# A change to a kernel

A Trainium2 kernel in raw Bass. Each change is traced through the code before it is run; then its result is given, and at the end why.

## The inputs

The reference program's inputs, by name, type and shape:

~~~text
x: float32 [8, 512, 512]
ctx_1024: float32 [8, 120, 512]
g_xattn: float32 [1]
g_ffn: float32 [1]
L0_xattn_Wq: float32 [512, 512]
L0_xattn_bq: float32 [512]
L0_xattn_Wk: float32 [512, 512]
L0_xattn_bk: float32 [512]
L0_xattn_Wv: float32 [512, 512]
L0_xattn_bv: float32 [512]
L0_xattn_We: float32 [8, 512, 512]
L0_xattn_be: float32 [8, 512]
L0_xattn_Wo: float32 [512, 512]
L0_xattn_bo: float32 [512]
L0_ffn_w_gate: float32 [512, 8]
L0_ffn_w_expert: float32 [512, 512]
L0_ffn_b_expert: float32 [512]
~~~

## The kernel

This version passes the check below. Parts that the changes do not touch are left out, as marked.

~~~python
from contextlib import ExitStack
import concourse.bass as bass
from concourse import mybir
F32 = mybir.dt.float32
F32R = mybir.dt.float32r
F16 = mybir.dt.float16
BF16 = mybir.dt.bfloat16
U32 = mybir.dt.uint32
ALU = mybir.AluOpType
ACT = mybir.ActivationFunctionType
AX = mybir.AxisListType
P = 128
B, S, D = 8, 512, 512
SK = 120
H, DK = 16, 32
NE = 8
CAP = 100
NT = S // P
NK = D // P
HJ = P // DK
# ... lines 21 to 27 left out
GATE_SCALE = 64.0
# ... lines 29 to 34 left out
STACK = 3 * DK + 1
NW = 4
ACT_STACKS = ((2, 0), (2, 1))
STACK_DMAS = 3 * HJ - len(ACT_STACKS)
FAR = 1.0e6
def build(nc, x, ctx, g_xattn, g_ffn, Wq, bq, Wk, bk, Wv, bv, We, be, Wo, bo, w_gate, w_expert, b_expert, out):
    assert x.shape == (B, S, D) and ctx.shape == (B, SK, D) and H * DK == D
# ... lines 42 to 45 left out
    k_scratch = nc.dram_tensor("k_scratch", (B, 3 * DK, HJ, NK * SK), F16, kind="Internal").ap()
    with ExitStack() as st:
        def sb(name, shape, dt):
            return st.enter_context(nc.sbuf_tensor(name, shape, dt))
# ... lines 50 to 52 left out
        wqT_hi = sb("wqT_hi", [P, NK, D], F16)
        wqT_lo = sb("wqT_lo", [P, NK, D], F16)
        mixT_hi = sb("mixT_hi", [P, NK, D], F16)
        mixT_lo = sb("mixT_lo", [P, NK, D], F16)
        with nc.sbuf_tensor("wkT_hi", [P, NK, D], F16) as wkT_hi, nc.sbuf_tensor("wkT_lo", [P, NK, D], F16) as wkT_lo:
            pass
        v_all = sb("v_all", [SK, B, D], F32)
        k_hi = sb("k_hi", [P, B, NK, SK], F16)
        mix_bias = sb("mix_bias", [P, D], F32)
        ident = sb("ident", [P, P], F32)
        tri = sb("tri", [P, P], BF16)
        ones_bf = sb("ones_bf", [P, P], BF16)
        den_sel = sb("den_sel", [SK, NK, DK], F32)
        head_sel = sb("head_sel", [P, NK, P], F16)
        gate_sum = sb("gate_sum", [P, 2 * NE], F32)
        low_row = sb("low_row", [P, 1], F32)
        hi_sign = sb("hi_sign", [P, 1], F32)
        wg = sb("wg", [P, NK, NE], F32)
        wgc = sb("wgc", [P, NK, 2 * NE], F32)
# ... lines 72 to 78 stand in the diff
        std1 = sb("std1", [P, 3, NT], F32)
        bias_rows = sb("bias_rows", [3 * NK, P], F32)
        bias_cols = sb("bias_cols", [P, 3 * NK], F32)
        bias_unit = sb("bias_unit", [P, 3 * NK], F32)
        gates = sb("gates", [1, 2], F32)
        tanh_g = sb("tanh_g", [P, 2], F32)
# ... lines 85 to 87 left out
        be_hi = sb("be_hi", [P, NK], F16)
        be_lo = sb("be_lo", [P, NK], F16)
# ... lines 90 to 102 left out
        with ExitStack() as pro:
# ... lines 104 to 107 left out
            woT_hi = pb("woT_hi", [P, NK, D], F16)
            woT_lo = pb("woT_lo", [P, NK, D], F16)
            sum_hi = pb("sum_hi", [P, NK, D], F16)
            sum_lo = pb("sum_lo", [P, NK, D], F16)
# ... lines 112 to 116 left out
        attn_hi = sb("attn_hi", [P, NK, S], F16)
        attn_lo = sb("attn_lo", [P, NK, S], F16)
        rden = sb("rden", [P, S], F32)
        rden_hi = sb("rden_hi", [P, S], F16)
        rden_both = sb("rden_both", [P, S], F16)
        xn_hi = sb("xn_hi", [P, NK, NT, P], F16)
        xn_lo = sb("xn_lo", [P, NK, NT, P], F16)
        with ExitStack() as pro:
            ctx_raw = pb("ctx_raw", [SK, B, D], F32)
            ctxT_hi = pb("ctxT_hi", [P, NK, B * SK], F16)
            ctxT_lo = pb("ctxT_lo", [P, NK, B * SK], F16)
            k_lo = pb("k_lo", [P, B, NK, SK], F16)
            bv_bc = pb("bv_bc", [SK, D], F32)
        xn = sb("xn", [P, NT, D], F32)
        xnT_hi = sb("xnT_hi", [P, NK, S], F16)
        xnT_lo = sb("xnT_lo", [P, NK, S], F16)
        k_stack = sb("k_stack", [P, 2, HJ, NK * SK], F16)
        q_hi = sb("q_hi", [P, NK, S], F16)
        q_lo = sb("q_lo", [P, NK, S], F16)
        q_stack = sb("q_stack", [P, HJ, NK, S], F16)
        neg_max = sb("neg_max", [P, NT, HJ, NK], F32)
        shift = sb("shift", [H, S], F16)
# ... lines 139 to 168 left out
        ps = st.enter_context(nc.psum_tensor("ps", [P, 8, 512], F32))
        quad = ps[:, 0:4, :]
        num_b, den_b, g0_b, g1_b = (ps[:, i, :] for i in range(4, 8))
        pair_b = (g1_b, g0_b)
# ... lines 173 to 177 left out
        s_setv = sem("s_setv")
# ... lines 179 to 215 left out
        s_rec = sem("s_rec")
        s_rhi = sem("s_rhi")
        s_rlo = sem("s_rlo")
# ... lines 219 to 222 left out
        s_mix = sem("s_mix")
# ... lines 224 to 231 left out
        s_x2t = [[sem(f"s_x2t{part}{pair}") for part in ("h", "l")] for pair in range(2)]
        s_rowt = [[sem(f"s_rowt{part}{pair}") for part in ("h", "l")] for pair in range(2)]
        s_route = sem("s_route")
        s_sd1 = sem("s_sd1")
        s_mg = sem("s_mg")
        s_mgh = sem("s_mgh")
# ... lines 238 to 240 left out
        s_px = sem("s_px")
        s_pxe = sem("s_pxe")
        s_pat = sem("s_pat")
# ... lines 244 to 281 left out
        def unit(name, pe, needs=(), act=None, dve=None):
# ... lines 283 to 286 left out
            if late:
                bank = (4, 7, 6, 4, 7, 6)[i - late[0]]
                before = next(u["done"] for u in reversed(units) if u["bank_no"] == bank)
            else:
                bank, before = i % 8, units[i - 8]["done"] if i >= 8 else []
            units.append(dict(pe=pe, needs=list(needs), free=before, bank=ps[:, bank, :], bank_no=bank,
# ... lines 293 to 300 left out
        def pair_evac(hi, lo, view, scale):
            return dict(act=lambda e, b: e.activation(hi, view(b), ACT.Copy, scale=scale),
                        dve=lambda e, b: e.scalar_tensor_tensor(out=lo, in0=view(b), scalar=scale,
                                                                in1=hi, op0=ALU.mult, op1=ALU.subtract))
        def turn(src_of, n, cols, rows):
            def pe(e, b):
                for i in range(n):
                    ins = e.transpose(b[0:rows, i * cols:(i + 1) * cols], src_of(i), ident[0:cols, 0:cols])
# ... lines 309 to 322 left out
        def weight_units(name, whole=None, pair=None, scale=1.0):
            for i in range(NK):
                pe = turn(lambda k, i=i: slots[slot_of[name]][:, i, k * P:(k + 1) * P], NK, P, P)
                cols = slice(i * P, (i + 1) * P)
# ... lines 327 to 332 left out
        def products3(e, out_, a, b):
            steps = [(k, pa, pb_) for k in range(NK) for pa, pb_ in ((0, 0), (0, 1), (1, 0))]
            for i, (k, pa, pb_) in enumerate(steps):
                ins = e.matmul(out_, a(pa, k), b(pb_, k), start=(i == 0), stop=(i == len(steps) - 1))
            return ins
        def k_units(half, between=()):
            lo_b, hi_b = half * HALF, (half + 1) * HALF
            for g in range(NK):
# ... lines 341 to 344 left out
                unit(("k", half, g), pe,
# ... lines 346 to 349 left out
                     dve=lambda e, b, g=g: e.scalar_tensor_tensor(
                         out=k_lo[:, lo_b:hi_b, g, :], in0=b[:, 0:HALF * SK].rearrange("p (b s) -> p b s", s=SK),
                         scalar=bias_cols[:, NK + g:NK + g + 1], in1=k_hi[:, lo_b:hi_b, g, :],
                         op0=ALU.add, op1=ALU.subtract))
                if g < len(between):
                    between[g]()
        def v_unit(b_):
# ... lines 357 to 359 left out
            unit(("v", b_), pe,
                 needs_of(*[("wvT", k) for k in range(NK)], ("ctxT", b_)) + [(s_const, 16 * N_CONST)],
                 dve=lambda e, b: e.scalar_tensor_tensor(out=v_all[:, b_, :], in0=b[0:SK, :], scalar=1.0 / V_SCALE,
                                                          in1=bv_bc[:, :], op0=ALU.mult, op1=ALU.add))
        def be_unit():
# ... lines 365 to 369 left out
            def parts(e, b):
                e.tensor_scalar(be_col[:, :], b[:, 0:NK], 1.0 / NE, None, ALU.mult)
                return e.scalar_tensor_tensor(out=be_lo[:, :], in0=b[:, 0:NK], scalar=BIAS_SCALE / NE, in1=be_hi[:, :],
                                              op0=ALU.mult, op1=ALU.subtract)
            unit("be_col", col, [(s_const, 16 * N_CONST), (s_set, 4)],
                 act=lambda e, b: e.activation(be_hi[:, :], b[:, 0:NK], ACT.Copy, scale=BIAS_SCALE / NE), dve=parts)
        def gate_mean_unit():
# ... lines 377 to 381 left out
            unit("wg_mean", mean, needs_of("wg") + [(s_set, 4)],
                 dve=lambda e, b: e.scalar_tensor_tensor(
                     out=wgc[:, :, NE:2 * NE], in0=b[:, 0:NE].unsqueeze(1).to_broadcast([P, NK, NE]),
# ... lines 385 to 390 left out
        def gate_rows_unit():
            def pe(e, b):
                for i in range(NE):
                    ins = e.transpose(b[:, i * NK:(i + 1) * NK], wg_rows[:, :, i], ident[0:NK, 0:NK])
# ... lines 395 to 397 left out
        def gate_out_rows_unit():
            def pe(e, b):
                for n in range(NK):
                    ins = e.matmul(b[0:NE, :], wgc[:, n, NE:2 * NE], slots[slot_of["woT"]][:, n, :],
# ... lines 402 to 409 left out
        def gate_bias_unit():
            def pe(e, b):
                for o in range(NK):
                    e.matmul(b[0:2 * NE, 0:1], wog[:, o, :], be_col[:, o:o + 1], start=(o == 0), stop=False)
                for n in range(NK):
                    ins = e.matmul(b[0:2 * NE, 0:1], wgc[:, n, :], bias_cols[:, 2 * NK + n:2 * NK + n + 1],
# ... lines 416 to 419 left out
        def mix_units():
            def three(e, b, left, right):
                steps = [(o, i, j) for o in range(NK) for i, j in ((0, 0), (0, 1), (1, 0))]
                for n, (o, i, j) in enumerate(steps):
# ... lines 424 to 426 left out
            unit("mix_bias", lambda e, b: three(e, b, lambda i, o: (be_hi, be_lo)[i][:, o:o + 1].to_broadcast([P, P]), wo),
                 needs_of("be_col", *[("woT", k) for k in range(NK)]) + [(s_bo, 16)],
                 dve=lambda e, b: e.scalar_tensor_tensor(out=mix_bias[:, :], in0=b[:, :],
                                                         scalar=1.0 / (BIAS_SCALE * OUT_SCALE), in1=bo_bc[:, :],
                                                         op0=ALU.mult, op1=ALU.add))
            for k in range(NK):
                def pe(e, b, k=k):
                    return three(e, b, lambda i, o: (sum_hi, sum_lo)[i][:, o, k * P:(k + 1) * P], wo)
                unit(("mix", k), pe, needs_of(*[("woT", o) for o in range(NK)]) + [(s_sumh, 1), (s_suml, k + 1)]
                     + ([(s_qhi, 3 + k), (s_qlo, 3 + k)] if k < 2 else []),
                     act=lambda e, b, k=k: e.activation(mixT_hi[:, k, :], b, ACT.Copy, scale=mix_scale[:, 0:1]),
                     dve=lambda e, b, k=k: e.scalar_tensor_tensor(
                         out=mixT_lo[:, k, :], in0=b, scalar=mix_scale[:, 0:1], in1=mixT_hi[:, k, :],
                         op0=ALU.mult, op1=ALU.subtract))
# ... lines 441 to 447 left out
        def x_unit(t):
            cols = slice(t * P, (t + 1) * P)
            unit(("x", t), turn(lambda k: xn[:, t, k * P:(k + 1) * P], NK, P, P), consts + [(s_xn, t + 1)],
                 **pair_evac(xnT_hi[:, :, cols], xnT_lo[:, :, cols], lambda b: b.rearrange("p (k s) -> p k s", k=NK), 1.0))
# ... lines 452 to 485 left out
        last_turn = {n: 1 + max(i for i, u in enumerate(units) if u["done"] == made[(n, NK - 1)])
                     for n in ("wkT", "wvT", "wqT", "woT")}
        last_turn["woT"] = 1 + max(i for i, u in enumerate(units) if u["done"] == made["wogT"])
        CTX_TURNED = 1 + max(i for i, u in enumerate(units) if u["done"] == made[("ctxT", B - 1)])
# ... lines 490 to 518 left out
        def places_bank(b):
            return den_b if b == B - 1 else g1_b if b == B - 2 else g0_b
        def table_bank(b):
            return g0_b if b == B - 3 else g1_b
# ... lines 523 to 527 left out
        def _(e):
# ... lines 529 to 564 left out
            def turn_x(b):
                e.wait_ge(s_q, 4 * b)
                e.wait_ge(s_px, b)
                e.wait_ge(s_xhi, 4 * b)
                turn_rows(e, xnT_hi, xn_hi, s_xth)
                e.wait_ge(s_xlo, 4 * b)
                turn_rows(e, xnT_lo, xn_lo, s_xtl)
# ... lines 572 to 575 left out
            def turn_pairs(dst, src, ready, s_):
                for pair in range(2):
                    for part in range(2):
                        e.wait_ge(ready[part][0], ready[part][1] + 2 * pair + 2)
                        e.dma_start(dst[part][:, 8 * pair:8 * (pair + 1), :],
                                    src[part].rearrange("p x c -> p (x c)")[:, 8 * P * pair:8 * P * (pair + 1)],
                                    transpose=True).then_inc(s_[pair][part], 16)
            first_units_over(e)
            for r in range(-1, B):
                if ok(r + 1):
                    slot = (r + 1) % 2
                    e.wait_ge(s_sc, 4 * max(0, r))
                    load(k_stack[0:3 * DK, slot, :, :], k_scratch[r + 1], s_ks[slot])
# ... lines 589 to 603 left out
                if ok(r + 1):
                    e.wait_ge(s_sc, 4 * (r + 1))
                    e.wait_ge(s_qhi, 4 * (r + 2))
                    for part, src in ((0, q_hi), (2, q_hi), (1, q_lo)):
                        if part == 1:
                            e.wait_ge(s_qlo, 4 * (r + 2))
                        for j in range(HJ):
                            if (part, j) not in ACT_STACKS:
                                load(q_stack[part * DK:(part + 1) * DK, j, :, :], src[j * DK:(j + 1) * DK, :, :], s_rq)
                    e.wait_ge(s_sh, r + 2)
                    load(q_stack[3 * DK:STACK, :, :, :].rearrange("o j g s -> o (j g) s"),
# ... lines 615 to 628 left out
        def _(e):
            def mm(out_, a, b, start=True, stop=True, **kw):
                return e.matmul(out_, a, b, start=start, stop=stop, **kw)
            def prepare(_, i):
# ... lines 633 to 635 left out
                u["pe"](e, u["bank"]).then_inc(s_pt, 1)
# ... lines 637 to 639 left out
            def parts3(bank, a_hi, a_lo, b_hi, b_lo, hi_wait=None, lo_wait=None, steps_of=slice(None)):
                steps = [(a_hi(k), b(k), hi_wait, k) for k in range(NK) for b in (b_hi, b_lo)]
                steps += [(a_lo(k), b_hi(k), lo_wait, k) for k in range(NK)]
                for i, (a, b, wait, k) in list(enumerate(steps))[steps_of]:
                    if wait:
                        e.wait_ge(wait[0], wait[1] + k + 1)
                    ins = mm(bank, a, b, start=(i == 0), stop=(i == len(steps) - 1))
                return ins
            def scores(b, g):
                if g == 0:
                    e.wait_ge(s_setv, SETV - 2)
# ... lines 651 to 658 left out
                for j in range(HJ):
                    ins = mm(quad[0:SK, j, :], k_stack[0:STACK, b % 2, j, g * SK:(g + 1) * SK],
                             q_stack[0:STACK, j, g, :])
                ins.then_inc(s_sc, 1)
            def weight_sums(b, g):
# ... lines 664 to 669 left out
                for j in range(HJ):
                    row = slice(j * DK, (j + 1) * DK)
                    ins = mm(den_b[row, :], den_sel[:, g, :], probs[:, g % 2, j, :], start=(g == 0), stop=(g == NK - 1))
                if g == NK - 1:
                    ins.then_inc(s_den, 1)
            def value_sums(b, g):
                if g:
                    e.wait_ge(s_num, 4 * b + g)
                for j in range(HJ):
                    row = slice(j * DK, (j + 1) * DK)
                    col = g * P + j * DK
                    ins = mm(num_b[row, :], v_all[:, b, col:col + DK], probs[:, g % 2, j, :])
                ins.then_inc(s_val, 1)
            def values(b, g):
                weight_sums(b, g)
                value_sums(b, g)
            def gate_mix(b, _):
                if b == 0:
                    e.wait_ge(s_pxe, 2)
                    for s_, n in made["gateT"]:
                        e.wait_ge(s_, n)
                    for k in range(NK):
# ... lines 692 to 701 stand in the diff
                    first_units_over(e)
                e.wait_ge(s_xth, 16 * b)
                e.wait_ge(s_xtl, 16 * b)
# ... lines 705 to 720 stand in the diff
                    ins = mm(num_b[:, t * 2 * NE:(t + 1) * 2 * NE], partT[:, t * P:(t + 1) * P], gate_sum[:, :])
                ins.then_inc(s_lg, 1)
            def q_steps(b, g, steps_of):
                col = slice(g * P, (g + 1) * P)
                return parts3(pair_b[g % 2], lambda k: wqT_hi[:, k, col], lambda k: wqT_lo[:, k, col],
                              lambda k: xnT_hi[:, k, :], lambda k: xnT_lo[:, k, :], steps_of=steps_of)
            def q_begin(b, g):
# ... lines 728 to 732 left out
                    e.wait_ge(s_xtl, 16 * b)
                    if ok(b - 2):
                        e.wait_ge(s_x1, 4 * (b - 1) - 1)
                    if ok(b - 3):
                        e.wait_ge(s_tab, b - 2)
# ... lines 738 to 744 stand in the diff
                else:
                    e.wait_ge(s_qhi, 4 * b + g - 1)
                    e.wait_ge(s_qlo, 4 * b + g - 1)
                q_steps(b, g, slice(0, 6))
            def q_end(b, g):
                q_steps(b, g, slice(6, 3 * NK)).then_inc(s_q, 1)
            def q_tile(b, g):
                q_begin(b, g)
                q_end(b, g)
            def max_scores(b, g):
# ... lines 755 to 759 left out
                for t in range(NT):
                    for j in range(HJ):
                        row = slice(j * DK, (j + 1) * DK)
                        ins = mm(quad[:, j, t * SK:(t + 1) * SK], q_hi[row, g, t * P:(t + 1) * P], k_hi[row, b, g, :])
                ins.then_inc(s_ms, 1)
            def spread_rden(b, g):
                bank = (den_b, num_b)[g % 2]
                e.wait_ge(s_rhi, b + 1)
                e.wait_ge(s_rlo, b + 1)
# ... lines 769 to 772 left out
                mm(bank, head_sel[:, g, :], rden_both[:, :]).then_inc(s_bc, 1)
            def mix_steps(b, t, steps_of):
                tok = slice(t * P, (t + 1) * P)
                return parts3(pair_b[t % 2], lambda k: attn_hi[:, k, tok], lambda k: attn_lo[:, k, tok],
                              lambda k: mixT_hi[:, k, :], lambda k: mixT_lo[:, k, :],
                              (s_ahi, 4 * b), (s_alo, 4 * b), steps_of)
            def mix_begin(b, t):
# ... lines 780 to 784 left out
                        tail_bank_free(e, "mix", t)
                else:
                    e.wait_ge(s_x1, 4 * b + t - 1)
                mix_steps(b, t, slice(0, NK))
            def mix_middle(b, t):
                mix_steps(b, t, slice(NK, 2 * NK))
            def mix_high(b, t):
                mix_begin(b, t)
                mix_middle(b, t)
            def mix_low(b, t):
                mix_steps(b, t, slice(2 * NK, 3 * NK)).then_inc(s_mix, 1)
            def max_turn(b, _):
                e.wait_ge(s_mx, 4 * b + 4)
                if ok(b - 1):
                    e.wait_ge(s_at, 4 * (b - 1) + 3)
                for t in range(NT):
                    ins = e.transpose(den_b[0:H, t * P:(t + 1) * P], neg_max[:, t, :, :], ident[:, :])
                ins.then_inc(s_mt, 1)
            def places(b, _):
                e.wait_ge(s_ch, b + 1)
# ... lines 805 to 812 left out
                bank = places_bank(b)[:, 0:NT * NE]
                mm(bank, tri[:, :], ch, stop=False)
                mm(bank, ones_bf[:, :], base_cnt[:, b % 2, :, :].rearrange("p t e -> p (t e)"),
                   start=False).then_inc(s_pl, 1)
            def table_rows(b, _):
# ... lines 818 to 825 left out
                for t in range(NT):
                    ins = mm(table_bank(b)[0:CAP, 0:NW * NE], place_hot[:, t, :],
                             entry[:, t, :, :].rearrange("p w e -> p (w e)"), start=(t == 0), stop=(t == NT - 1))
                ins.then_inc(s_tb, 1)
            def late_unit(i):
                return prepare, 1, N_FIRST + i
            run([-1], [
                (q_tile, 1, 0), (route_x, 1, 0), (max_scores, 1, 0), (q_tile, 1, 1), (q_tile, 1, 2), (max_scores, 1, 1),
                (q_tile, 1, 3), (max_scores, 1, 2), late_unit(0), (max_scores, 1, 3), late_unit(1), (max_turn, 1, 0),
                late_unit(2), late_unit(3), (scores, 1, 0), late_unit(4), late_unit(5),
# ... lines 836 to 848 stand in the diff
                e.wait_ge(s_txn, x_ + 1)
                tail_bank_free(e, "row", x_)
                for k in range(NK):
                    ins = e.transpose(tail_bank("row", x_)[:, k * P:k * P + CAP], row_n[:, x_ % 4, k * P:(k + 1) * P],
                                      ident[0:CAP, 0:CAP])
                ins.then_inc(s_tt, 1)
            def expert3(bank, hi, lo):
                steps = [(hi(k), b(k)) for k in range(NK) for b in (lambda k: wqT_hi[:, k, :], lambda k: wqT_lo[:, k, :])]
                steps += [(lo(k), wqT_hi[:, k, :]) for k in range(NK)]
                for i, (a, b) in enumerate(steps):
                    ins = mm(bank, a, b, start=(i == 0), stop=(i == len(steps) - 1))
                return ins
            def row_product(_, x_):
# ... lines 862 to 865 left out
                if x_ < 4:
                    e.wait_ge(s_thi, x_ + 1)
                    e.wait_ge(s_tlo, x_ + 1)
                    tok = slice(x_ * P, (x_ + 1) * P)
                    hi, lo = (lambda k: xnT_hi[:, k, tok]), (lambda k: xnT_lo[:, k, tok])
                else:
# ... lines 872 to 874 left out
                    hi, lo = ((lambda k, a=a: a[:, (x_ - 4) * NK + k, :]) for a in row_turned)
                expert3(quad[:, x_ % 4, :], hi, lo).then_inc(s_tmm, 1)
            def last_product(_, t):
# ... lines 878 to 880 left out
                hi, lo = ((lambda k, a=a: a[:, t * NK + k, :]) for a in x2_turned)
                expert3(quad[:, t, :], hi, lo).then_inc(s_lm, 1)
            run([B - 1], [
                (logits, -1, 0), (scores, 0, 1), (values, 0, 0), (table_rows, -2, 0), (scores, 0, 2), (values, 0, 1),
                (places, -1, 0),
                (scores, 0, 3), (weight_sums, 0, 2), (table_rows, -1, 0), (weight_sums, 0, 3), (value_sums, 0, 2),
# ... lines 887 to 889 left out
                (mix_high, 0, 0), (mix_low, 0, 0), (mix_high, 0, 1), (mix_low, 0, 1), (route_attn, 0, 0),
                (mix_high, 0, 2), (mix_low, 0, 2), (logits, 0, 0), (mix_high, 0, 3), (mix_low, 0, 3),
                (row_product, 0, 2), (row_product, 0, 3), (row_product, 0, 4), (row_product, 0, 5), (row_product, 0, 6),
                (places, 0, 0), (row_product, 0, 7),
# ... lines 894 to 896 left out
        def _(e):
            def act(out_, in_, func=ACT.Copy, **kw):
                return e.activation(out_, in_, func, **kw)
            for i, b_ in enumerate((bq, bk, bo)):
                e.dma_start(bias_rows[i * NK:(i + 1) * NK, :], b_.rearrange("(t p) -> t p", p=P)).then_inc(s_bqk, 16)
            def store_k(half):
                for s_, n in last_k[half]:
                    e.wait_ge(s_, n)
                for part, src in enumerate((k_hi, k_hi, k_lo)):
                    for j in range(HJ):
                        bs = slice(half * HALF, (half + 1) * HALF)
                        e.dma_start(k_scratch[bs, part * DK:(part + 1) * DK, j, :].rearrange("b d s -> d b s"),
                                    src[j * DK:(j + 1) * DK, bs, :, :].rearrange("d b g s -> d b (g s)")
                                    ).then_inc(s_kst, 16)
            def prepare(_, i):
                u = units[i]
                if u["act"] is not None:
                    e.wait_ge(s_pt, i + 1)
                    u["act"](e, u["bank"]).then_inc(s_pa, 1)
            def x_hi(b, t):
# ... lines 917 to 940 left out
            def rden_high(b, _):
                e.wait_ge(s_rec, b + 1)
                e.wait_ge(s_bc, 4 * b)
                act(rden_hi[:, :], rden[:, :], scale=hi_sign[:, 0:1]).then_inc(s_rhi, 1)
# ... lines 945 to 948 left out
            def attn_high(b, g):
                e.wait_ge(s_at, 4 * b + g + 1)
                e.wait_ge(s_mix, 4 * b)
                e.wait_ge(s_pat, b)
                act(attn_hi[:, g, :], attn[:, g, :]).then_inc(s_ahi, 1)
            def exp(b, g):
# ... lines 955 to 958 left out
                act(probs[:, g % 2, :, :], quad[0:SK, :, :], ACT.Exp,
                    scale=1.0 / (QK_SCALE * QK_SCALE * float(DK) ** 0.5)).then_inc(s_ex, 1)
            def q_high(b, g):
# ... lines 962 to 965 left out
            def stack_q(b, i):
                part, j = ACT_STACKS[i]
                e.wait_ge(s_qhi, 4 * b + 4)
                e.wait_ge(s_sc, 4 * b)
                act(q_stack[part * DK:(part + 1) * DK, j, :, :],
                    q_hi[j * DK:(j + 1) * DK, :, :]).then_inc(s_rsk, 1)
            def value_out(b, g):
# ... lines 973 to 975 left out
                act(attn[:, g, :], num_b, scale=1.0 / RDEN_SCALE).then_inc(s_num, 1)
            def route_x_out(b, _):
                e.wait_ge(s_px, b + 1)
                e.wait_ge(s_pte, max(0, b - 1))
                act(part_x[:, b % 2, :], g0_b).then_inc(s_pxe, 1)
# ... lines 981 to 983 left out
            def expert_high(b, _):
                if b == B - 1:
                    e.wait_ge(s_we, 16)
                    e.wait_ge(s_q, 4 * B)
                    act(wqT_hi[:, :, :], xb[:, B % NX, :, :], scale=FFN_SCALE).then_inc(s_wehi, 1)
# ... lines 989 to 996 stand in the diff
                if x_ >= 4:
                    e.wait_ge(s_tt, x_ - 3)
                act(row_n[:, x_ % 4, :], rows[:, x_, :], ACT.Identity, scale=table[:, 3, x_:x_ + 1],
                    bias=row_shift[:, x_:x_ + 1]).then_inc(s_txn, 1)
            def row_high(_, x_):
# ... lines 1002 to 1007 left out
                if x_ == 0:
                    e.wait_ge(s_q, 4 * B)
                    e.wait_ge(s_px, B)
                act(xnT_hi[:, :, x_ * P:x_ * P + CAP],
# ... lines 1012 to 1017 left out
            run([-1], [
                (q_high, 1, 0), (route_x_out, 1, 0), (sum_high, 1, 0), (q_high, 1, 1), (q_high, 1, 2), (q_high, 1, 3),
                (stack_q, 1, 0),
                (stack_q, 1, 1), late_unit(1), (x_hi, 2, 0), (x_hi, 2, 1), (shift_row, 1, 0), late_unit(2),
                (x_hi, 2, 2), (x_hi, 2, 3), late_unit(3), (exp, 1, 0), late_unit(4), late_unit(5),
# ... lines 1023 to 1029 stand in the diff
                (stack_q, 1, 0), (stack_q, 1, 1), (expert_high, 1, 0), (shift_row, 1, 0), (exp, 1, 0),
            ])
            run([B - 1], [
                (exp, 0, 1), (value_out, 0, 0), (gate_exp, -1, 0), (exp, 0, 2), (value_out, 0, 1),
                (exp, 0, 3), (value_out, 0, 2), (value_out, 0, 3),
                (rden_high, 0, 0), (row_norm, 0, 0), (row_high, 0, 0), (row_norm, 0, 1), (attn_high, 0, 0),
# ... lines 1036 to 1041 left out
        def _(e):
            e.memset(wgc[:, :, :], 0.0).then_inc(s_setv, 1)
            e.memset(den_sel[:, :, :], 0.0).then_inc(s_setv, 1)
            e.wait_ge(s_setv, 2)
            for g in range(NK):
                e.memset(den_sel[:, g, g::NK], 1.0 / (ATTN_SCALE * RDEN_SCALE)).then_inc(s_setv, 1)
            e.wait_ge(s_set, 2)
            for g in range(NK):
                e.tensor_tensor(head_sel[:, g, :].rearrange("p (j d) -> p j d", d=DK),
                                ident[:, g::DK].unsqueeze(2).to_broadcast([P, HJ, DK]),
                                ident[:, NK + g::DK].unsqueeze(2).to_broadcast([P, HJ, DK]),
                                ALU.add).then_inc(s_setv, 1)
            e.tensor_reduce(low_row[:, :], ident[:, :].rearrange("p (m o g) -> p o m g", o=2, g=NK)[:, 1, :, :],
# ... lines 1055 to 1067 stand in the diff
            e.memset(bias_unit[:, 0:2 * NK], QK_SCALE).then_inc(s_setv, 1)
            e.memset(bias_unit[:, 2 * NK:3 * NK], 1.0).then_inc(s_setv, 1)
            e.wait_ge(s_setv, SETV - 2)
            def stats1(b, t):
                e.wait_ge(s_x[b % NX], 16 * (b // NX + 1))
                if b:
# ... lines 1074 to 1079 left out
            def prepare(_, i):
                u = units[i]
                if u["dve"] is not None:
# ... lines 1083 to 1085 left out
                    u["dve"](e, u["bank"]).then_inc(s_pv, 1)
            def normalise1(b, t):
# ... lines 1088 to 1091 left out
                e.tensor_scalar(xn[:, t, :], xb[:, b % NX, t, :], mv[:, b % 2, t, 0:1], rstd[:, b % 2, t:t + 1],
                                ALU.subtract, ALU.mult).then_inc(s_xn, 1)
            def x_lo(b, t):
                e.wait_ge(s_xhi, 4 * (b - 1) + t + 1)
                e.wait_ge(s_xtl, 16 * (b - 1))
                e.tensor_tensor(xn_lo[:, :, t, :], xn[:, t, :].rearrange("p (k s) -> p k s", k=NK),
                                xn_hi[:, :, t, :], ALU.subtract).then_inc(s_xlo, 1)
            for i in range(N_FIRST):
# ... lines 1100 to 1109 stand in the diff
                    for t in range(NT):
                        stats1(0, t)
                    moments1(0, 0)
                if units[i]["done"] == made[("v", 5)]:
                    for t in range(NT):
                        stats1(1, t)
                    moments1(1, 0)
            first_units_over(e)
            def sum_low(_, k):
                e.wait_ge(s_sumh, 1)
                cols = slice(k * P, (k + 1) * P)
                e.scalar_tensor_tensor(out=sum_lo[:, :, cols], in0=w_sum[:, :, cols], scalar=SUM_SCALE,
                                       in1=sum_hi[:, :, cols], op0=ALU.mult, op1=ALU.subtract).then_inc(s_suml, 1)
            def scale_bias(_, __):
# ... lines 1124 to 1126 left out
                e.tensor_scalar(mix_bias[:, :], mix_bias[:, :], tanh_g[:, 0:1], None, ALU.mult).then_inc(s_setv, 1)
                e.tensor_scalar(cb_col[0:2 * NE, :], cb_col[0:2 * NE, :], tanh_g[0:2 * NE, 0:1], ATTN_SCALE * MIX_SCALE,
                                ALU.mult, ALU.mult).then_inc(s_setv, 1)
            def reciprocal(b, _):
                e.wait_ge(s_den, b + 1)
                e.wait_ge(s_rhi, b)
                e.wait_ge(s_rlo, b)
                e.reciprocal(rden[:, :], den_b).then_inc(s_rec, 1)
            def rden_low(b, _):
                e.wait_ge(s_rhi, b + 1)
                e.wait_ge(s_rec, b + 1)
                e.scalar_tensor_tensor(out=rden_both[:, :], in0=rden[:, :], scalar=low_row[:, 0:1],
                                       in1=rden_hi[:, :], op0=ALU.mult, op1=ALU.subtract).then_inc(s_rlo, 1)
            def divide(b, g):
                e.wait_ge(s_bc, 4 * b + g + 1)
                e.tensor_tensor(attn[:, g, :], (den_b, num_b)[g % 2], attn[:, g, :], ALU.mult).then_inc(s_at, 1)
            def x1_tile(b, t):
                e.wait_ge(s_mix, 4 * b + t + 1)
                e.wait_ge(s_xbias, b + 1)
                row = xb[:, b % NX, t, :]
                e.scalar_tensor_tensor(out=row, in0=pair_b[t % 2], scalar=1.0 / (ATTN_SCALE * MIX_SCALE), in1=row,
                                       op0=ALU.mult, op1=ALU.add).then_inc(s_x1, 1)
# ... lines 1149 to 1161 left out
            def normalise2(b, t):
# ... lines 1163 to 1165 left out
                e.tensor_scalar(xn[:, t, :], xb[:, b % NX, t, :], mv[:, 2 + b % 2, t, 0:1],
                                rstd[:, 2 + b % 2, t:t + 1], ALU.subtract, ALU.mult).then_inc(s_x2n, 1)
            def q_low(b, g):
                e.wait_ge(s_qhi, 4 * b + g + 1)
                e.scalar_tensor_tensor(out=q_lo[:, g, :], in0=pair_b[g % 2], scalar=bias_cols[:, g:g + 1],
                                       in1=q_hi[:, g, :], op0=ALU.add, op1=ALU.subtract).then_inc(s_qlo, 1)
            def maxima(b, g):
                e.wait_ge(s_ms, 4 * b + g + 1)
                e.wait_ge(s_mt, b)
                e.tensor_reduce(neg_max[:, :, :, g], quad[:, :, 0:NT * SK].rearrange("p j (t s) -> p t j s", t=NT),
                                AX.X, ALU.max, negate=True).then_inc(s_mx, 1)
# ... lines 1177 to 1183 left out
            def route_sum(b, _):
                e.wait_ge(s_setv, SETV)
                e.wait_ge(s_pat, b + 1)
                e.wait_ge(s_pxe, b + 1)
                e.wait_ge(s_lg, b)
                e.scalar_tensor_tensor(out=partT[:, :], in0=num_b, scalar=cb_col[:, 0:1], in1=part_x[:, b % 2, :],
                                       op0=ALU.add, op1=ALU.add).then_inc(s_pte, 1)
            def logit_sum(b, _):
                e.wait_ge(s_lg, b + 1)
                e.wait_ge(s_sd1, b + 1)
                lg = num_b[:, 0:NT * 2 * NE].rearrange("p (t h e) -> p t h e", h=2, e=NE)
                link(e.tensor_tensor(l_raw[:, :, :], lg[:, :, 0, :], wide(std1[:, b % 3, :]), ALU.mult))
                e.tensor_tensor(l_raw[:, :, :], l_raw[:, :, :], lg[:, :, 1, :], ALU.add).then_inc(s_lraw, 1)
            def logit_gap(b, _):
                e.wait_ge(s_lraw, b + 1)
                link(e.tensor_reduce(l_max[:, :], l_raw[:, :, :], AX.X, ALU.max))
                link(e.tensor_tensor(l_dif[:, :, :], l_raw[:, :, :], wide(l_max[:, :]), ALU.subtract))
                e.wait_ge(s_rs2, b + 1 if b < B - 1 else B + 1)
                e.tensor_tensor(l_sub[:, :, :], l_dif[:, :, :], wide(rstd[:, 2 + b % 2, :]), ALU.mult).then_inc(s_lsub, 1)
            def choose(b, _):
# ... lines 1204 to 1208 left out
                link(e.tensor_reduce(top_rank[:, :], ranked[:, :, :], AX.X, ALU.max))
                link(e.tensor_tensor(choice[:, :, :], ranked[:, :, :], wide(top_rank[:, :]), ALU.is_equal))
                for t in range(NT):
                    nxt = base_cnt[:, b % 2, t + 1, :] if t + 1 < NT else base_cnt[:, (b + 1) % 2, 0, :]
                    ins = e.tensor_tensor(nxt, base_cnt[:, b % 2, t, :], choice[:, t, :], ALU.add)
                    if t + 1 < NT:
                        link(ins)
                    else:
                        ins.then_inc(s_ch, 1)
            def gate_value(b, _):
                e.wait_ge(s_lexp, b + 1)
                e.wait_ge(s_en, b)
                link(e.tensor_reduce(l_sum[:, :], l_exp[:, :, :], AX.X, ALU.add))
                e.reciprocal(gate[:, :], l_sum[:, :]).then_inc(s_gt, 1)
# ... lines 1223 to 1229 stand in the diff
                if b < B - 1:
                    return
                e.wait_ge(s_wehi, 1)
                k = slice(2 * half, 2 * half + 2)
                e.scalar_tensor_tensor(out=wqT_lo[:, k, :], in0=xb[:, B % NX, k, :], scalar=FFN_SCALE,
                                       in1=wqT_hi[:, k, :], op0=ALU.mult, op1=ALU.subtract).then_inc(s_welo, 1)
            def read_places(b, _):
# ... lines 1237 to 1241 left out
                link(e.tensor_reduce(place[:, :], place_all[:, :, :], AX.X, ALU.add))
            def enter_rows(b, _):
                e.wait_ge(s_gt, b + 1)
                e.wait_ge(s_tb, b)
                link(e.tensor_scalar(token[:, :], token_iota[:, :], float(b * S), None, ALU.add))
# ... lines 1247 to 1255 left out
            def add_table(b, _):
# ... lines 1257 to 1260 left out
                e.tensor_tensor(tab, table_bank(b)[0:CAP, 0:NW * NE], tab, ALU.add).then_inc(s_tab, 1)
            late_unit = lambda i: (prepare, 1, N_FIRST + i)
            run([-1], [
                (q_low, 1, 0), (maxima, 1, 0), (q_low, 1, 1), (q_low, 1, 2), (maxima, 1, 1), (q_low, 1, 3),
                (maxima, 1, 2), (sum_low, 1, 0), late_unit(0), (maxima, 1, 3), (sum_low, 1, 1), (sum_low, 1, 2),
                (sum_low, 1, 3), (normalise1, 2, 0), (normalise1, 2, 1), (normalise1, 2, 2), (normalise1, 2, 3),
                late_unit(1), (x_lo, 2, 0), (x_lo, 2, 1), late_unit(2), (x_lo, 2, 2), (x_lo, 2, 3), late_unit(3),
                (scale_bias, 1, 0), late_unit(4),
            ])
            run(range(0, B - 1), [
# ... lines 1271 to 1279 stand in the diff
                (route_sum, 0, 0), (stats2, 0, 0), (stats2, 0, 1), (x1_tile, 0, 2),
                (gate_value, -1, 0), (enter_rows, -1, 0), (enter_places, -1, 0), (expert_low, 1, 0),
                (x1_tile, 0, 3),
            ])
            def row_index(_, __):
# ... lines 1285 to 1287 left out
                e.scalar_tensor_tensor(out=row_ix[:, :], in0=far[:, :], scalar=-1.0, in1=table[:, 0, :],
                                       op0=ALU.add, op1=ALU.add).then_inc(s_row, 1)
# ... lines 1290 to 1294 left out
            def row_lo(_, x_):
                e.wait_ge(s_thi, x_ + 1)
                if x_ >= 4:
                    e.wait_ge(s_xtl, 16 * (B - 1))
                    e.tensor_tensor(row_parts[1][0:CAP, x_ - 4, :], row_n[:, x_ % 4, :], row_parts[0][0:CAP, x_ - 4, :],
                                    ALU.subtract).then_inc(s_tlo, 1)
                    return
                tok = slice(x_ * P, x_ * P + CAP)
                bank = tail_bank("row", x_).rearrange("p (k s) -> p k s", k=NK)[:, :, 0:CAP]
                e.tensor_tensor(xnT_lo[:, :, tok], bank, xnT_hi[:, :, tok],
                                ALU.subtract).then_inc(s_tlo, 1)
            def row_bias(_, x_):
# ... lines 1307 to 1309 left out
                e.scalar_tensor_tensor(out=rows[:, x_, :], in0=b_bc[0:CAP, :], scalar=bias_coef[:, x_:x_ + 1],
                                       in1=rows[:, x_, :], op0=ALU.mult, op1=ALU.add).then_inc(s_rb, 1)
            def row_out(_, x_):
                e.wait_ge(s_tmm, x_ + 1)
                e.wait_ge(s_rb, x_ + 1)
                e.scalar_tensor_tensor(out=rows[:, x_, :], in0=quad[0:CAP, x_ % 4, :], scalar=coef[:, x_:x_ + 1],
                                       in1=rows[:, x_, :], op0=ALU.mult, op1=ALU.add).then_inc(s_to, 1)
            def last_attn_low(b, g):
                e.wait_ge(s_ahi, 4 * b + g + 1)
                e.wait_ge(s_mix, 4 * b)
                e.wait_ge(s_pat, b)
                e.tensor_tensor(attn_lo[:, g, :], attn[:, g, :], attn_hi[:, g, :],
                                ALU.subtract).then_inc(s_alo, 1)
            def x2_lo(_, t):
                e.wait_ge(s_x2h, t + 1)
                e.tensor_tensor(x2_parts[1][:, t, :], xn[:, t, :], x2_parts[0][:, t, :], ALU.subtract).then_inc(s_x2l, 1)
# ... lines 1326 to 1333 left out
            def last_bias(b, t):
# ... lines 1335 to 1338 left out
                e.scalar_tensor_tensor(out=row, in0=b_bc[:, :], scalar=last_gate[:, t:t + 1], in1=row,
                                       op0=ALU.mult, op1=ALU.add).then_inc(s_lb, 1)
            def last_out(b, t):
# ... lines 1342 to 1345 left out
                e.scalar_tensor_tensor(out=row, in0=quad[:, t, :], scalar=last_coef[:, t:t + 1], in1=row,
                                       op0=ALU.mult, op1=ALU.add).then_inc(s_lo, 1)
            run([B - 1], [
                (logit_sum, -1, 0), (stats2, -1, 2), (stats2, -1, 3), (moments2, -1, 0),
                (logit_gap, -1, 0), (choose, -1, 0), (gate_value, -1, 0), (add_table, -2, 0), (enter_rows, -1, 0),
                (read_places, -1, 0), (enter_places, -1, 0), (expert_low, 0, 1), (add_table, -1, 0), (row_index, 0, 0),
                (reciprocal, 0, 0), (rden_low, 0, 0), (row_lo, 0, 0), (divide, 0, 0), (divide, 0, 1), (row_lo, 0, 1),
# ... lines 1353 to 1360 left out
                (row_out, 0, 3), (x2_lo, 0, 2), (x2_lo, 0, 3), (row_bias, 0, 5), (logit_gap, 0, 0), (choose, 0, 0),
                (row_out, 0, 4), (gate_value, 0, 0), (row_bias, 0, 6), (row_out, 0, 5), (row_bias, 0, 7),
                (row_out, 0, 6), (read_places, 0, 0), (last_coefs, 0, 0), (last_bias, 0, 0), (row_out, 0, 7),
# ... lines 1364 to 1367 left out
        def _(e):
# ... lines 1369 to 1372 left out
            made_const(e.memset(ident[:, :], 0.0))
            e.wait_ge(s_set, 1)
            made_const(e.affine_select(out=ident[:, :], in_=ident[:, :], compare_op=ALU.not_equal, fill=1.0,
# ... lines 1376 to 1393 left out
            def rsqrt(done_mv, s_ve, s_rs, mean_var, tmp, dst, half_c):
                e.tensor_scalar(tmp, mean_var, EPS, None, ALU.add).then_inc(s_ve, 1)
# ... lines 1396 to 1410 left out
            def last_rstd2(b, half):
                t = slice(2 * half, 2 * half + 2)
# ... lines 1413 to 1418 left out
            def sum_we(ex):
# ... lines 1420 to 1426 left out
                e.tensor_tensor(w_sum[:, :, :], first, slots[slot_of[f"we{ex}"]], ALU.add).then_inc(s_ws, 1)
# ... lines 1428 to 1436 left out
            for i in range(2):
                made_const(e.memset(k_stack[3 * DK:STACK, i, :, :], SHIFT_UNIT))
                e.wait_ge(s_set, n[0])
            def attn_low(b, g):
                e.wait_ge(s_ahi, 4 * b + g + 1)
                e.wait_ge(s_mix, 4 * b)
                e.wait_ge(s_pat, b)
                e.tensor_tensor(attn_lo[:, g, :], attn[:, g, :], attn_hi[:, g, :],
                                ALU.subtract).then_inc(s_alo, 1)
            def add_bias(b, _):
                e.wait_ge(s_setv, SETV)
                e.wait_ge(s_xn, 4 * b + 4)
                for t in range(NT):
                    row = xb[:, b % NX, t, :]
                    ins = e.tensor_tensor(row, row, mix_bias[:, :], ALU.add)
                ins.then_inc(s_xbias, 1)
            def clear_rows(b, _):
                prologue_over(e)
# ... lines 1455 to 1461 stand in the diff
            run(range(2, B - 2), batch)
            run([B - 2], [(rstd2, -1, 0)] + attn_lows + [(add_bias, 1, 0)])
            e.wait_ge(s_clr, 2)
            e.indirect_dma_start(
                out=rows[:, 0, :], out_offset=None, in_=x_flat[:, :],
# ... lines 1467 to 1507 left out
~~~

## The check

Each version is built for the chip and then run in the instruction-level simulator with its race detector on. The run must end, and the outputs must be finite and agree with the reference within bounds. A version can fail by a data race, a semaphore race, a deadlock, NaN or inf, wrong values, a read of memory that it has not written, or a refusal by the build. The simulator fills memory that was never written with NaN and refuses most reads of bytes that still belong to an earlier tile.

## Change 1, to the kernel above

~~~diff
--- before.py
+++ after.py
@@ -72,7 +72,7 @@
         wog = sb("wog", [P, NK, 2 * NE], F32)
         cb_col = sb("cb_col", [P, 1], F32)
         route_hi = sb("route_hi", [P, 2, NK, DK], F16)
-        route_lo = sb("route_lo", [P, 2, NK, DK], F16)
+        route_both = sb("route_both", [P, 2, NK, DK], F16)
         part_x = sb("part_x", [P, 2, S], F32)
         partT = sb("partT", [P, S], F32)
         pos_half = sb("pos_half", [P, NT], F32)
@@ -692,10 +692,10 @@
                         ins = e.transpose(g0_b[:, k * NE:(k + 1) * NE], partT[0:NE, k * P:(k + 1) * P],
                                           ident[0:NE, 0:NE])
                     ins.then_inc(s_mg, 1)
-            def route3(bank, part, hi, lo):
-                for i, (w, a) in enumerate(((route_hi, hi), (route_lo, hi), (route_hi, lo))):
+            def route2(bank, part, hi, lo):
+                for i, (w, a) in enumerate(((route_both, hi), (route_hi, lo))):
                     for k in range(NK):
-                        ins = mm(bank[k * DK:(k + 1) * DK, :], w[:, part, k, :], a[:, k, :], start=(i == 0), stop=(i == 2))
+                        ins = mm(bank[k * DK:(k + 1) * DK, :], w[:, part, k, :], a[:, k, :], start=(i == 0), stop=(i == 1))
                 return ins
             def route_x(b, _):
                 if b == 0:
@@ -705,16 +705,16 @@
                 if ok(b - 2):
                     e.wait_ge(s_x1, 4 * (b - 1))
                 if b == 0:
-                    e.wait_ge(s_route, 2)
+                    e.wait_ge(s_route, 3)
                 elif b == 1:
                     e.wait_ge(s_qhi, 4)
                     e.wait_ge(s_qlo, 4)
-                route3(g0_b, 0, xnT_hi, xnT_lo).then_inc(s_px, 1)
+                route2(g0_b, 0, xnT_hi, xnT_lo).then_inc(s_px, 1)
             def route_attn(b, _):
                 e.wait_ge(s_ahi, 4 * b + 4)
                 e.wait_ge(s_alo, 4 * b + 4)
                 e.wait_ge(s_at, 4 * b + 4)
-                route3(num_b, 1, attn_hi, attn_lo).then_inc(s_pat, 1)
+                route2(num_b, 1, attn_hi, attn_lo).then_inc(s_pat, 1)
             def logits(b, _):
                 e.wait_ge(s_pte, b + 1)
                 for t in range(NT):
@@ -738,7 +738,7 @@
                 elif g == 1:
                     e.wait_ge(s_pxe, b + 1)
                     if b == 1:
-                        e.wait_ge(s_mgh, 1)
+                        e.wait_ge(s_mgh, 2)
                         e.wait_ge(s_mgl, 1)
                     elif ok(b - 2):
                         e.wait_ge(s_plr, b - 1)
@@ -836,13 +836,13 @@
             ])
             run(range(0, B - 1), [
                 (logits, -1, 0), (table_rows, -2, 0), (scores, 0, 1), (values, 0, 0), (scores, 0, 2),
-                (values, 0, 1), (route_x, 1, 0), (scores, 0, 3), (gate_mix, 0, 0), (q_tile, 1, 0),
-                (values, 0, 2), (places, -1, 0), (max_scores, 1, 0), (values, 0, 3),
+                (values, 0, 1), (route_x, 1, 0), (scores, 0, 3), (gate_mix, 0, 0), (q_begin, 1, 0),
+                (places, -1, 0), (q_end, 1, 0), (values, 0, 2), (max_scores, 1, 0), (values, 0, 3),
                 (q_tile, 1, 1), (q_tile, 1, 2), (max_scores, 1, 1),
                 (spread_rden, 0, 0), (spread_rden, 0, 1), (q_begin, 1, 3), (spread_rden, 0, 2), (spread_rden, 0, 3),
                 (q_end, 1, 3),
                 (mix_high, 0, 0), (max_scores, 1, 2), (mix_low, 0, 0), (mix_high, 0, 1),
-                (max_scores, 1, 3), (mix_low, 0, 1), (route_attn, 0, 0), (mix_begin, 0, 2), (max_turn, 1, 0),
+                (max_scores, 1, 3), (route_attn, 0, 0), (mix_low, 0, 1), (mix_begin, 0, 2), (max_turn, 1, 0),
                 (mix_middle, 0, 2), (mix_low, 0, 2), (mix_high, 0, 3), (scores, 1, 0), (mix_low, 0, 3),
             ])
             def row_turn(_, x_):
@@ -989,8 +989,9 @@
             def gate_mix_high(b, _):
                 if b == 0:
                     e.wait_ge(s_mg, 1)
-                    act(route_hi[:, 1, :, NE:2 * NE],
-                        g0_b[:, 0:NK * NE].rearrange("p (k e) -> p k e", k=NK)).then_inc(s_mgh, 1)
+                    for part in (route_hi, route_both):
+                        act(part[:, 1, :, NE:2 * NE],
+                            g0_b[:, 0:NK * NE].rearrange("p (k e) -> p k e", k=NK)).then_inc(s_mgh, 1)
             def row_norm(_, x_):
                 e.wait_ge(s_ga[x_], 16)
                 e.wait_ge(s_row, 2)
@@ -1023,7 +1024,7 @@
             ])
             run(range(0, B - 1), [
                 (exp, 0, 1), (value_out, 0, 0), (exp, 0, 2), (x_hi, 2, 0), (value_out, 0, 1), (x_hi, 2, 1),
-                (route_x_out, 1, 0), (exp, 0, 3), (gate_mix_high, 0, 0), (q_high, 1, 0), (x_hi, 2, 2), (x_hi, 2, 3),
+                (route_x_out, 1, 0), (x_hi, 2, 2), (exp, 0, 3), (gate_mix_high, 0, 0), (q_high, 1, 0), (x_hi, 2, 3),
                 (value_out, 0, 2), (value_out, 0, 3), (gate_exp, -1, 0),
                 (q_high, 1, 1), (rden_high, 0, 0), (q_high, 1, 2), (attn_high, 0, 0), (attn_high, 0, 1),
                 (attn_high, 0, 2), (attn_high, 0, 3), (q_high, 1, 3),
@@ -1055,13 +1056,13 @@
                             AX.XY, ALU.add).then_inc(s_setv, 1)
             e.wait_ge(s_setv, 11)
             e.tensor_scalar(hi_sign[:, :], low_row[:, :], 2.0, -1.0, ALU.mult, ALU.add).then_inc(s_setv, 1)
-            e.tensor_reduce(gate_sum[:, :], ident[:, :].rearrange("p (k c) -> p c k", k=NK)[:, 0:2 * NE, :],
-                            AX.X, ALU.add).then_inc(s_setv, 1)
+            e.tensor_reduce(gate_sum[:, :], ident[:, :].rearrange("p (k h c) -> p c k h", k=NK, h=2),
+                            AX.XY, ALU.add).then_inc(s_setv, 1)
             e.wait_ge(s_setv, 13)
             for half, unit_of in enumerate((1.0 / GATE_SCALE, 1.0 / (ATTN_SCALE * MIX_SCALE))):
                 cols = slice(half * NE, (half + 1) * NE)
                 e.tensor_scalar(gate_sum[:, cols], gate_sum[:, cols], unit_of, None, ALU.mult).then_inc(s_setv, 1)
-            for part in (route_hi, route_lo):
+            for part in (route_hi, route_both):
                 e.memset(part[:, :, :, :], 0.0).then_inc(s_setv, 1)
             e.memset(cb_col[:, :], 0.0).then_inc(s_setv, 1)
             e.memset(wog[:, :, :], 0.0).then_inc(s_setv, 1)
@@ -1100,10 +1101,11 @@
                 prepare(0, i)
                 if units[i]["done"] == made["wg_mean"]:
                     e.wait_ge(*made["wg_mean"][0])
-                    e.tensor_scalar(route_hi[:, 0, :, 0:NE], wgc[:, :, NE:2 * NE], GATE_SCALE, None,
-                                    ALU.mult).then_inc(s_route, 1)
-                    e.wait_ge(s_route, 1)
-                    e.scalar_tensor_tensor(out=route_lo[:, 0, :, 0:NE], in0=wgc[:, :, NE:2 * NE], scalar=GATE_SCALE,
+                    for part in (route_hi, route_both):
+                        e.tensor_scalar(part[:, 0, :, 0:NE], wgc[:, :, NE:2 * NE], GATE_SCALE, None,
+                                        ALU.mult).then_inc(s_route, 1)
+                    e.wait_ge(s_route, 2)
+                    e.scalar_tensor_tensor(out=route_both[:, 0, :, 2 * NE:3 * NE], in0=wgc[:, :, NE:2 * NE], scalar=GATE_SCALE,
                                            in1=route_hi[:, 0, :, 0:NE], op0=ALU.mult,
                                            op1=ALU.subtract).then_inc(s_route, 1)
                 if units[i]["done"] == made[("k", 1, 1)]:
@@ -1223,7 +1225,7 @@
             def gate_mix_low(b, _):
                 if b == 0:
                     e.wait_ge(s_mgh, 1)
-                    e.tensor_tensor(route_lo[:, 1, :, NE:2 * NE],
+                    e.tensor_tensor(route_both[:, 1, :, 3 * NE:4 * NE],
                                     g0_b[:, 0:NK * NE].rearrange("p (k e) -> p k e", k=NK),
                                     route_hi[:, 1, :, NE:2 * NE], ALU.subtract).then_inc(s_mgl, 1)
             def expert_low(b, half):
@@ -1271,9 +1273,9 @@
                 (logit_sum, -1, 0), (stats1, 2, 0), (stats1, 2, 1), (stats1, 2, 2), (stats1, 2, 3), (moments1, 2, 0),
                 (add_table, -2, 0), (stats2, -1, 2), (stats2, -1, 3), (moments2, -1, 0),
                 (normalise1, 2, 0), (normalise1, 2, 1), (normalise1, 2, 2), (normalise1, 2, 3),
-                (logit_gap, -1, 0), (choose, -1, 0), (x_lo, 2, 0), (x_lo, 2, 1), (gate_mix_low, 0, 0), (q_low, 1, 0),
-                (x_lo, 2, 2), (x_lo, 2, 3), (read_places, -1, 0),
-                (reciprocal, 0, 0), (maxima, 1, 0), (rden_low, 0, 0), (q_low, 1, 1),
+                (logit_gap, -1, 0), (choose, -1, 0), (x_lo, 2, 0), (x_lo, 2, 1), (gate_mix_low, 0, 0), (read_places, -1, 0),
+                (x_lo, 2, 2), (q_low, 1, 0), (x_lo, 2, 3),
+                (reciprocal, 0, 0), (maxima, 1, 0), (q_low, 1, 1),
                 (divide, 0, 0), (divide, 0, 1), (q_low, 1, 2), (divide, 0, 2), (divide, 0, 3), (maxima, 1, 1),
                 (q_low, 1, 3),
                 (maxima, 1, 2), (x1_tile, 0, 0), (maxima, 1, 3), (x1_tile, 0, 1),
@@ -1455,7 +1457,12 @@
                 e.wait_ge(s_mg, 1)
                 e.memset(rows[:, :, :], 0.0).then_inc(s_clr, 1)
                 e.memset(row_ix[:, :], 0).then_inc(s_clr, 1)
-            attn_lows = [(attn_low, 0, g) for g in range(NK)]
+            def rden_low(b, _):
+                e.wait_ge(s_rhi, b + 1)
+                e.wait_ge(s_rec, b + 1)
+                e.scalar_tensor_tensor(out=rden_both[:, :], in0=rden[:, :], scalar=low_row[:, 0:1],
+                                       in1=rden_hi[:, :], op0=ALU.mult, op1=ALU.subtract).then_inc(s_rlo, 1)
+            attn_lows = [(rden_low, 0, 0)] + [(attn_low, 0, g) for g in range(NK)]
             batch = [(rstd1, 2, 0), (rstd2, -1, 0)] + attn_lows + [(add_bias, 1, 0)]
             run(range(-1, 2), batch)
             clear_rows(0, 0)
~~~

### Trace

1. Hunks in order.
- `route_lo` becomes `route_both`, same shape [P, 2, NK, DK] F16.
- `route3` (three passes) becomes `route2` (two passes), into `g0_b` or `num_b`. `s_route` is awaited at 3.
- `q_begin(1, 1)` waits `s_mgh` at 2.
- PE list: `places` sits between `q_begin(1,0)` and `q_end(1,0)`, ahead of `values(0,2)`. `route_attn` precedes `mix_low(0,1)`.
- `gate_mix_high` makes two ACT writes, so two `s_mgh` increments.
- ACT list: `x_hi(2,2)` moves before `exp(0,3)`.
- `gate_sum` reduces over k and h. The memset names `route_both`.
- Prologue: two `tensor_scalar` and one `scalar_tensor_tensor`, so `s_route` reaches 3.
- `gate_mix_low` writes columns 3*NE:4*NE.
- DVE list: `read_places` earlier, `q_low(1,0)` after `x_lo(2,2)`, `rden_low` removed.
- Pool: `rden_low` added ahead of the `attn_low` entries.

2. Algebra of `route2`. With NE=8 and DK=32, part 0 of `route_both` holds hi at 0:8 and lo at 16:24. Part 1 holds hi at 8:16 and lo at 24:32. Pass 0 gives hi·a_hi in rows 0..15 and lo·a_hi in rows 16..31 of each 32-row group. Pass 1 adds hi·a_lo to the hi rows. All three old products exist. Do the lo rows reach the logits? `"p (k h c) -> p c k h", k=NK, h=2` gives c=16, so partition p feeds column p mod 16. Rows 16..23 feed columns 0..7 and rows 24..31 feed 8..15, each with its half's scale. The output is [P, 16] over reduced axes XY. `cb_col` is zeroed and its printed scaling touches only rows 0:2*NE, so the bias is not doubled. The values agree.

3. PSUM flags. For each k the output is `bank[k * DK:(k + 1) * DK, :]`, one quadrant. `start=(i == 0)` clears only that quadrant's bits, and `stop` at i == 1 is the last pass. All 128 rows are written, so `part_x` and `partT` read no stale row.

4. First writes of `route_both`. The memset on DVE is followed by `e.wait_ge(s_setv, SETV - 2)`; the memset count stays two. The prologue then raises `s_route` to 1 and 2, waits 2, and raises it to 3. PE waits 3 before `route_x(0)`. The lo operation reads `route_hi` after 2. This closes.

5. Part 1 writes. ACT writes `route_hi` (`s_mgh` 1), then `route_both[.., 8:16]` (`s_mgh` 2). DVE waits 1, reads `route_hi` and writes `route_both[.., 24:32]`, bytes disjoint from the ACT write. PE waits `s_mgh` 2 and `s_mgl` 1 in `q_begin(1, 1)`, ahead of `route_attn(0)` in its list and before rewriting `g0_b`. Both increments come from ACT, a strict FIFO, so the first increment is the first write. No byte race exists.

6. Does anything keep ACT's second read of `g0_b` apart from DVE's read of it? `gate_mix_low` still has `e.wait_ge(s_mgh, 1)`, met after the first activation. The second reads the same bank and columns without a wait on DVE. The Trainium skill's PSUM page says reads against reads on one bank × quadrant also raise a collision on silicon. Here they can overlap. No byte is changed by either, so a detector of conflicting memory accesses that needs a write sees none. Whether the simulator enforces the read-read rule is not shown. This stays a real risk.

7. `places` between q halves. `q_begin(b+1,0)` opens a group in `pair_b[0]` = `g1_b`. In the loop, `places` serves at most batch 5, and `places_bank(5)` is `g0_b`, so the open group is untouched. `g0_b` was read by `route_x_out(b+1)`. The waits of `places` are partly left out (805 to 812). The old predecessor `values(b,2)` needed only `exp(b,2)` and value outputs that ACT issued before `route_x_out`, so the move removes no visible order on `s_pxe`. Afterwards `q_begin(b+1,1)` waits `s_plr` at b, which `read_places(b-1)` should give.

8. Could the new orders deadlock? Middle trip b=3: PE `places(2)` needs `choose(2)`. DVE reaches it after `logit_sum`, `stats2`, `normalise1(5)` and `logit_gap`, which need PE's opening `logits(2)` and Pool's `rstd1(5)`, `rstd2(2)`. None needs `q_end(4,0)`. DVE then runs `x_lo(5,0)` and `x_lo(5,1)`, fed by early ACT entries, then `read_places(2)`, fed by PE `places(2)`. `x_lo(5,2)` needs ACT `x_hi(5,2)`, now before `exp(3,3)`, and its inputs come from `normalise1`. `q_low(4,0)` needs `q_high(4,0)`, after `q_end`. No cycle appears in printed waits. In trip 0 `places` has no batch, and `gate_mix` → `gate_mix_high` → `gate_mix_low` goes forward.

9. `route_attn` before `mix_low(0,1)`. The open mix group is in `g0_b`; `route_attn` writes `num_b`. Its wait `s_at` at 4b+4 means `divide(b,3)` has read `num_b`. `attn_low` on Pool needs only older `s_mix` and `s_pat`. `route_sum` waits `s_pat`. Closed.

10. `rden_low` on Pool. Operands `rden`, `rden_hi`, `low_row` and `rden_both` are all SBUF, so GpSimd's bar on PSUM is not met. `low_row` was written on DVE, which passed its `s_setv` waits before `s_rec`. `rden_high` waits `s_bc` at 4b, so the old `rden_both` has been read once `s_rhi` is b+1. `reciprocal(b+1)` waits `s_rlo` at b+1 before overwriting `rden`. The Trainium skill does not say that `scalar_tensor_tensor` is barred from GpSimd.

11. Coverage and increments of `s_rlo`. The list `attn_lows` enters `batch` and the B-2 run, so Pool serves 0..6; DVE's final list still serves 7. Are two incrementers racing? DVE's `reciprocal(7)` waits `s_rlo` at 7 before `rden_low(7)` raises it to 8, so all Pool increments are earlier. Pool's earlier work in a trip (`rstd1`, `rstd2`) depends on DVE entries ahead of `reciprocal`; no cycle with `spread_rden`.

12. Weighing. Values, zero columns, flags, counts and orders close. The riskiest access is ACT's second read of `g0_b` beside DVE's read: its bytes are protected from PE by `e.wait_ge(s_mgh, 2)`, but the two readers stay unordered. If read-read bank overlap is enforced, the failure would be B; next comes a refusal of the Pool instruction. Neither is shown to be certain, so the forecast is a pass, with real doubt from step 6.

Verdict before the run: it passes the check (chance of passing: 66 in 100).

### Result

The version was refused by the build.

~~~text
ValueError: I-6967: Engine Pool is invalid for TensorScalarPtr instruction. Must be DVE. A scalar_tensor_tensor runs only on the Vector engine (DVE), and the compiler refuses the program. Use nc.vector.scalar_tensor_tensor
  line 1369, in build: @block.gpsimd
  line 1467, in _: run(range(-1, 2), batch)
  line 504, in run: step(r + ahead, arg)
  line 1463, in rden_low: e.scalar_tensor_tensor(out=rden_both[:, :], in0=rden[:, :], scalar=low_row[:, 0:1],
~~~

## Trying a fix

The build refuses the first traced `rden_low` on Pool: a `scalar_tensor_tensor`, named TensorScalarPtr in the message, must run on DVE. The change added that function to the Pool block and put `(rden_low, 0, 0)` at the head of `attn_lows`, so `run(range(-1, 2), batch)` reaches it. Step 10 checked memory and order but accepted the instruction. The repair must form `rden * low_row - rden_hi` on Pool with operations it accepts. `tensor_tensor` already runs there in `attn_low` and `add_bias`, so a multiply with `low_row` broadcast and then a subtraction keep the move; going back to DVE would undo it. The subtraction reads what the multiply wrote, so a semaphore must join them. The other printed `scalar_tensor_tensor` calls, batch 7's `rden_low` included, stand on DVE.

~~~diff
--- before.py
+++ after.py
@@ -217,4 +217,5 @@
         s_rhi = sem("s_rhi")
         s_rlo = sem("s_rlo")
+        s_rmul = sem("s_rmul")
         s_bc = sem("s_bc")
         s_at = sem("s_at")
@@ -1461,6 +1462,8 @@
                 e.wait_ge(s_rhi, b + 1)
                 e.wait_ge(s_rec, b + 1)
-                e.scalar_tensor_tensor(out=rden_both[:, :], in0=rden[:, :], scalar=low_row[:, 0:1],
-                                       in1=rden_hi[:, :], op0=ALU.mult, op1=ALU.subtract).then_inc(s_rlo, 1)
+                e.tensor_tensor(rden[:, :], rden[:, :], low_row[:, 0:1].to_broadcast([P, S]),
+                                ALU.mult).then_inc(s_rmul, 1)
+                e.wait_ge(s_rmul, b + 1)
+                e.tensor_tensor(rden_both[:, :], rden[:, :], rden_hi[:, :], ALU.subtract).then_inc(s_rlo, 1)
             attn_lows = [(rden_low, 0, 0)] + [(attn_low, 0, g) for g in range(NK)]
             batch = [(rstd1, 2, 0), (rstd2, -1, 0)] + attn_lows + [(add_bias, 1, 0)]
~~~

Both instructions are of a kind that Pool already runs. The factor is 0 or 1, so the product is exact. Writing into `rden` is safe: `s_rhi` at b+1 follows ACT's read, and `reciprocal(b+1)` waits for `s_rlo`, raised only by the subtraction. One semaphore is added and no SBUF. Remaining risks are the semaphore total and faults that the refusal hid, above all the left-out waits of `places` and the two readers of `g0_b`. Chance of passing: 80 in 100.

The patched version failed with a data race.

~~~text
PsumBankConflict: PSUM bank conflict (core 0): DVE READ(ps) and the earlier Activation READ(ps) both use PSUM bank 6, partitions 0-31, and nothing orders them: the earlier instruction is Activation instruction #102 and engine DVE is only synchronized with Activation instructions through #101. Two engines may not access one 2048-byte PSUM bank within the same 32-partition quadrant at the same time, reads included and whether or not their bytes overlap (here partitions 0-127 on Activation and 0-127 on DVE): the bank is one single-ported RAM per partition and the hardware does not arbitrate. On trn2 the NEFF runs to completion and NRT reports TRAINIUM_NC_ERROR_TYPE_PSUM_COLLISION (NRT_EXEC_COMPLETED_WITH_ERR, code 1004), a colliding read can return corrupted data and a colliding Activation or DVE write is mostly dropped; measured for every pairing of a PE write, an Activation read or write and a DVE read or write in one block, clean across quadrants and across banks. Order the two with a semaphore wait, or put them on different banks. (neuron-cc's scheduler fences such pairs, in a pass 
~~~

### A second try, on top of the first

The first fault is gone: the build accepts `rden_low`, and a second fault that the refusal hid now shows. It is the pair of step 6. Bank 6 is `g0_b`. The change made `gate_mix_high` read it twice on ACT, each read raising `s_mgh`, while `gate_mix_low` on DVE still has `e.wait_ge(s_mgh, 1)`. That count is reached after the first read, likely instruction #101, so DVE's own read of `g0_b` may meet the second, likely #102. Both cover partitions 0-127, and the check refuses two unordered readers in one quadrant of a bank. The repair can place DVE's read after both ACT reads. Waiting for 2 does so in one line and keeps both writes. PE already waits for 2 and for `s_mgl` before reusing the bank. The message is cut at its end.

~~~diff
--- before.py
+++ after.py
@@ -1226,5 +1226,5 @@
             def gate_mix_low(b, _):
                 if b == 0:
-                    e.wait_ge(s_mgh, 1)
+                    e.wait_ge(s_mgh, 2)
                     e.tensor_tensor(route_both[:, 1, :, 3 * NE:4 * NE],
                                     g0_b[:, 0:NK * NE].rearrange("p (k e) -> p k e", k=NK),
~~~

ACT raises `s_mgh` to 2 with no need of DVE between its two activations, so the longer wait closes no cycle, and it orders the two readers of bank 6. `q_begin(1, 1)` still waits for both engines. The remaining risk is a later fault not yet reached, chiefly the moved `places`, whose waits are partly left out, or another unordered pair on `g0_b`; the rest of the traced orders hold. Chance of passing: 83 in 100.

The patched version passed the check.

The run confirms both patches together; the last cures the fault, though the patched version was not run on a chip. It gives up only the overlap of ACT's second activation with `gate_mix_low`. The Pool multiply and subtraction keep the move, at the price of a second Pool instruction and of `s_rmul`. The first patch alone got past the refusal and failed on the bank conflict; the second was not tested without the first. That the message's #101 and #102 are the two activations was a guess, marked likely. No other printed place needs mending.

## Why change 1 failed

The deciding rule comes from the builder's message: a `scalar_tensor_tensor` runs only on the Vector engine. Before the change the traced `rden_low` was issued there alone. Operand memory and semaphore counts do not enter into it.

The second rule comes from the run: two engines may not use one PSUM bank in the same quadrant unless something orders them, reads included. Before the change `gate_mix_high` made a single read of `g0_b`, and the wait for a count of 1 put the Vector read after it.

On a chip. The build refuses this version, so no program exists and nothing reaches a chip.

The trace in hindsight. Step 10 went wrong. It checked that all four operands are in SBUF and the orders around them, and then accepted `scalar_tensor_tensor` on GpSimd with nothing to show that this engine takes the instruction. Step 12 mentioned "a refusal of the Pool instruction" but ranked it behind step 6.

The printed code gave a warning, though no proof: every printed `scalar_tensor_tensor` outside the new function is issued by the Vector engine, while the printed Pool compute calls are `memset`, `affine_select`, `tensor_scalar` and `tensor_tensor`.

Step 6 saw truly that ACT's second read of `g0_b` and the Vector read were unordered, and left open whether the simulator enforces the rule for two readers. The first try's run shows that it does, so the forecast of a pass was wrong on two counts. With `gate_mix_low` waiting for `s_mgh` at 2, the patched version has no such overlap and passes, which bears out steps 7 to 9 as far as the check reaches.

To carry over. When a change moves an instruction to another engine, check that this engine accepts that very instruction as well as its operands' memory; a `scalar_tensor_tensor` must stay on the Vector engine. When a change adds an access to a PSUM bank, a read included, see that every other engine's access to the same bank and quadrant is ordered before or after it; here that meant raising the count that the Vector reader waits for.
